# Re-laying the state as rows for three of four chunks by VectorE block transposes and a DRAM round trip instead of TensorE transposes

A Trainium2 kernel in raw Bass, reviewed for correctness before it was run.

## The reference

~~~python
import numpy as np
import jax
import jax.numpy as jnp
def _softmax(x, axis=-1):
    return jax.nn.softmax(x, axis=axis)
def _gelu(x):
    return jax.nn.gelu(x, approximate=True)
def _silu(x):
    return jax.nn.silu(x)
def _sigmoid(x):
    return jax.nn.sigmoid(x)
def _layernorm(x, axis=-1, eps=1e-05):
    m = jnp.mean(x, axis=axis, keepdims=True)
    v = jnp.var(x, axis=axis, keepdims=True)
    return (x - m) / jnp.sqrt(v + eps)
def _scatter_add(tgt, idx, src, axis=0):
    return tgt.at[idx].add(src)
def _segment_sum(src, seg, n):
    return jax.ops.segment_sum(src, seg, n)
kernel_name = 'mk_adj_resnorm_d1_adj_r2_d5c88d'
def setup_inputs(seed: int=0):
    np.random.seed(seed)
    _w = jnp.asarray
    def _rec_inputs():
        import jax
        import jax.numpy as jnp
        _gk = jax.random.key(seed)
        x = -0.0005207 + 1.001 * jax.random.normal(jax.random.fold_in(_gk, 1), (2048, 256), jnp.float32)
        _a = jax.random.bernoulli(jax.random.fold_in(_gk, 2), 0.00390625, (2048, 2048))
        _a = jnp.logical_or(_a, jnp.swapaxes(_a, -1, -2))
        _a = jnp.logical_or(_a, jnp.eye(2048, dtype=bool))
        adj = _a.astype(jnp.int32)
        return (x, adj)
    x, adj = _rec_inputs()
    def _L0_gnn_setup():
        import jax, jax.numpy as jnp
        import numpy as np
        N = 2048
        STATE_DIM = 256
        OUTPUT_DIM = 256
        N_STEPS = 5
        W_STD = 0.02
        def _lin_params(key, out_dim, in_dim):
            W = jax.random.normal(key, (out_dim, in_dim), dtype=jnp.float32) * W_STD
            b = jnp.zeros((out_dim,), dtype=jnp.float32)
            return (W, b)
        key = jax.random.key(seed)
        ks = jax.random.split(key, 10)
        prop_state = jax.random.normal(ks[0], (N, STATE_DIM), dtype=jnp.float32)
        A = jax.random.randint(ks[1], (N, N), 0, 2, dtype=jnp.int64)
        in_W, in_b = _lin_params(ks[2], STATE_DIM, STATE_DIM)
        out_W, out_b = _lin_params(ks[3], STATE_DIM, STATE_DIM)
        r_W, r_b = _lin_params(ks[4], STATE_DIM, 3 * STATE_DIM)
        z_W, z_b = _lin_params(ks[5], STATE_DIM, 3 * STATE_DIM)
        h_W, h_b = _lin_params(ks[6], STATE_DIM, 3 * STATE_DIM)
        o1_W, o1_b = _lin_params(ks[7], STATE_DIM, STATE_DIM)
        o2_W, o2_b = _lin_params(ks[8], OUTPUT_DIM, STATE_DIM)
        return {'prop_state': prop_state, 'A': A, 'in_W': in_W, 'in_b': in_b, 'out_W': out_W, 'out_b': out_b, 'r_W': r_W, 'r_b': r_b, 'z_W': z_W, 'z_b': z_b, 'h_W': h_W, 'h_b': h_b, 'o1_W': o1_W, 'o1_b': o1_b, 'o2_W': o2_W, 'o2_b': o2_b}
    _L0_gnn_all = _L0_gnn_setup()
    _L0_gnn_in = {k: v for k, v in _L0_gnn_all.items() if k in ('in_W', 'in_b', 'out_W', 'out_b', 'r_W', 'r_b', 'z_W', 'z_b', 'h_W', 'h_b', 'o1_W', 'o1_b', 'o2_W', 'o2_b')}
    del _L0_gnn_all
    return {'x': x, 'adj': adj, 'L0_gnn_in_W': _L0_gnn_in['in_W'], 'L0_gnn_in_b': _L0_gnn_in['in_b'], 'L0_gnn_out_W': _L0_gnn_in['out_W'], 'L0_gnn_out_b': _L0_gnn_in['out_b'], 'L0_gnn_r_W': _L0_gnn_in['r_W'], 'L0_gnn_r_b': _L0_gnn_in['r_b'], 'L0_gnn_z_W': _L0_gnn_in['z_W'], 'L0_gnn_z_b': _L0_gnn_in['z_b'], 'L0_gnn_h_W': _L0_gnn_in['h_W'], 'L0_gnn_h_b': _L0_gnn_in['h_b'], 'L0_gnn_o1_W': _L0_gnn_in['o1_W'], 'L0_gnn_o1_b': _L0_gnn_in['o1_b'], 'L0_gnn_o2_W': _L0_gnn_in['o2_W'], 'L0_gnn_o2_b': _L0_gnn_in['o2_b']}
def reference(x, adj, L0_gnn_in_W, L0_gnn_in_b, L0_gnn_out_W, L0_gnn_out_b, L0_gnn_r_W, L0_gnn_r_b, L0_gnn_z_W, L0_gnn_z_b, L0_gnn_h_W, L0_gnn_h_b, L0_gnn_o1_W, L0_gnn_o1_b, L0_gnn_o2_W, L0_gnn_o2_b):
    import jax
    import jax.numpy as jnp
    def _L0_gnn_ref(prop_state, A, in_W, in_b, out_W, out_b, r_W, r_b, z_W, z_b, h_W, h_b, o1_W, o1_b, o2_W, o2_b):
        import jax, jax.numpy as jnp
        import numpy as np
        N = 2048
        STATE_DIM = 256
        OUTPUT_DIM = 256
        N_STEPS = 5
        W_STD = 0.02
        def _lin_params(key, out_dim, in_dim):
            W = jax.random.normal(key, (out_dim, in_dim), dtype=jnp.float32) * W_STD
            b = jnp.zeros((out_dim,), dtype=jnp.float32)
            return (W, b)
        Af = A.astype(prop_state.dtype)
        AfT = Af.T
        state = prop_state
        for _ in range(N_STEPS):
            s_in = state @ in_W.T + in_b
            s_out = state @ out_W.T + out_b
            a_in = Af @ s_in
            a_out = AfT @ s_out
            a = jnp.concatenate([a_in, a_out, state], axis=-1)
            r = jax.nn.sigmoid(a @ r_W.T + r_b)
            z = jax.nn.sigmoid(a @ z_W.T + z_b)
            joined = jnp.concatenate([a_in, a_out, r * state], axis=-1)
            h_hat = jnp.tanh(joined @ h_W.T + h_b)
            state = (1.0 - z) * state + z * h_hat
        out = jnp.tanh(state @ o1_W.T + o1_b) @ o2_W.T + o2_b
        return out
    x = _layernorm(x + _L0_gnn_ref(x, adj, L0_gnn_in_W, L0_gnn_in_b, L0_gnn_out_W, L0_gnn_out_b, L0_gnn_r_W, L0_gnn_r_b, L0_gnn_z_W, L0_gnn_z_b, L0_gnn_h_W, L0_gnn_h_b, L0_gnn_o1_W, L0_gnn_o1_b, L0_gnn_o2_W, L0_gnn_o2_b), axis=-1)
    return x
_drawn_inputs = setup_inputs
def setup_inputs(seed=0):
    import zlib
    import numpy as np
    out = dict(_drawn_inputs(seed))
    spreads = {'L0_gnn_in_b': (0.0, 0.298),
     'L0_gnn_out_b': (0.0, 0.1),
     'L0_gnn_r_b': (0.0, 2.0),
     'L0_gnn_z_b': (0.0, 2.0),
     'L0_gnn_h_b': (0.0, 0.8),
     'L0_gnn_o1_b': (0.0, 0.1),
     'L0_gnn_o2_b': (0.0, 0.1)}
    factors = {'L0_gnn_r_W': 200.0}
    for name, (base, spread) in spreads.items():
        noise = np.random.default_rng([zlib.crc32(name.encode()), seed]).standard_normal(out[name].shape)
        drawn = base * np.exp(spread * noise) if base else spread * noise
        out[name] = jnp.asarray(drawn.astype(out[name].dtype))
    for name, factor in factors.items():
        out[name] = (out[name] * factor).astype(out[name].dtype)
    return out
~~~

## The kernel before

This version passed the check below.

Parts that the change does not touch are left out, as marked.

~~~python
from contextlib import ExitStack
import concourse.bass as bass
from concourse import mybir
F32 = mybir.dt.float32
F32R = mybir.dt.float32r
I32 = mybir.dt.int32
U32 = mybir.dt.uint32
U16 = mybir.dt.uint16
U8 = mybir.dt.uint8
ALU = mybir.AluOpType
ACT = mybir.ActivationFunctionType
P = 128
CW = 512
EPS = 1e-5
N_STEPS = 5
MISMATCHES = 1 << 23
def wait(eng, sem, value):
    if not isinstance(value, int) or value > 0:
        eng.wait_ge(sem, value)
def fast_path(nc, block, flag, flag_ready, y_stored, x, adj, in_W, in_b, out_W, out_b, r_W, r_b, z_W, z_b, h_W, h_b,
              o1_W, o1_b, o2_W, o2_b, out):
    N, D = x.shape
    NB, NC, DB = N // P, N // CW, D // P
    BC = CW // P
    NG = 3
    R, Z, H = range(NG)
    HI, LO = range(2)
    NP = NB // 2
    RING, STAGES = 4, 3
    LEAD = RING
    LAST = N_STEPS - 1
    WARM_UP = 7
    S_GATE = NC * NG * DB
    GATE = NG * DB
    S_TWO, TWO = NC * DB, DB
    S_PAIR = NC * NP
    T_AT = {(2, 0): (0, 0), (2, 1): (0, 1), (2, 2): (1, 0), (2, 3): (1, 1), (3, 2): (2, 0), (3, 3): (2, 1)}
    FINAL_AT = {(2, 1): 0, (2, 2): 1, (3, 2): 2}
    with ExitStack() as ctx:
        def sb(name, shape, dt=F32):
            return ctx.enter_context(nc.sbuf_tensor(name, shape, dt))
        def sem(name):
            return ctx.enter_context(nc.semaphore(name))
# ... lines 44 to 46 left out
        ones_r = sb("ones_r", [P, P], F32R)
        rows = sb("rows", [P, 2, NB, D], F32R)
        stateT = sb("stateT", [P, DB, N])
        fold = sb("fold", [P, 2, DB, NG, D], F32R)
        own = sb("own", [P, 2, DB, NG, D], F32R)
# ... lines 52 to 79 left out
        NR = DB * NG * D
# ... lines 81 to 97 left out
        PACK = 8
        NPK = NB // PACK
        N_PACKS = 2 * NPK * (PACK - 1)
# ... lines 101 to 106 left out
        y = a8[:, 0:2, :, :].rearrange("p c b w -> p (c b w)").bitcast(F32).rearrange("p (b d) -> p b d", d=D)
        x_res = [r.rearrange("p (b d) -> p b d", d=D) for r in [res[:, c, :] for c in range(NC - 1)] + [deg_sum[:, :].bitcast(F32)]]
        fin_c = [[rows[:, part, :, :].rearrange("p b d -> p (b d)")[:, c * DB * CW:(c + 1) * DB * CW]
                  .rearrange("p (k w) -> p k w", k=DB) for part in (HI, LO)] for c in range(NC)]
        hid_c = [[ring[:, 2 * n + part] for part in (HI, LO)] for n in range(2)]
        bank = [ctx.enter_context(nc.psum_tensor(f"bank{i}", [P, CW], F32)) for i in range(8)]
        u_bank = bank[0:4]
        g_bank = bank[4:7]
        t_bank = bank[7]
        def turn_bank(k, h):
            return t_bank if h == 0 else u_bank[2] if k == NC - 1 else u_bank[0]
        out_bank = [bank[2:4], bank[4:6], bank[6:8], bank[2:4]]
        stage_loaded = [sem(f"f_stage_loaded{i}") for i in range(len(staged))]
# ... lines 120 to 149 left out
        check_read = sem("f_check_read")
        degree_read = sem("f_degree_read")
        agg_done = sem("f_agg_done")
        u_hi = sem("f_u_hi")
# ... lines 154 to 158 left out
        gate_read = sem("f_gate_read")
        gate_act = sem("f_gate_act")
        rs_ready = sem("f_rs_ready")
        rs_hi = sem("f_rs_hi")
        rs_lo = sem("f_rs_lo")
        turn_done = sem("f_turn_done")
        row_hi = sem("f_row_hi")
        row_lo = sem("f_row_lo")
        state_new = sem("f_state_new")
        chain = sem("f_chain")
        odd_link = sem("f_odd_link")
        odd_ready = sem("f_odd_ready")
        odd_done = sem("f_odd_done")
# ... lines 172 to 192 left out
        N_PREP = NG * 4 + 2
        PREP = [(k, 0) for k in (0, 1, "own")]
# ... lines 195 to 198 left out
        ACT_AHEAD = {("fold", 1): [("x", 0), ("x", 1)], ("o", 1): [("pair", 0), ("pair", 1)]}
        DVE_AHEAD = {("own", 0): [("degree", 0)], ("own", 1): [("degree", 1)], ("fold", 1): [("degree", 2), ("x", 0)],
# ... lines 201 to 206 left out
        BATCHES = [(0, NB - 2 * BC), (NB - 2 * BC, NB - BC), (NB - BC, NB)]
        BY_DVE = [NB - 6, NB - 4, NB - 2]
        BY_POOL = [2, 5, 9]
        starts = [c * BC for c in range(NC)] + [NB - BC // 2, NB]
        TREE = [NB // 2 * CW // 4 >> n for n in range(4)]
        @block.sync
        def _(sp):
            for g, w in enumerate((r_W, z_W, h_W)):
                sp.dma_start(gate_raw[g], w.rearrange("(b p) k -> p b k", p=P)).then_inc(w_loaded[g], 16)
                if g == 1:
                    for n, w in enumerate((in_W, out_W)):
                        sp.dma_start(lin_raw[:, n], w.rearrange("(b p) k -> p b k", p=P)).then_inc(lin_loaded, 16)
            sp.dma_start(x_raw, x_v).then_inc(x_loaded, 16)
            for n, w in enumerate((o1_W, o2_W)):
                sp.dma_start(o_raw[:, n], w.rearrange("(b p) k -> p b k", p=P)).then_inc(o_loaded, 16)
            for c in range(NC):
                for p in range(NP):
                    q = c * NP + p
                    slot, loads = slot_of(q)
                    if loads > 1:
                        before = slot if loads == 2 else q - STAGES
                        sp.wait_ge(pair_ready, before + 1)
                        sp.wait_ge(pair_stored, before + 1)
                    sp.dma_start(staged[slot], adj_v[:, 2 * p:2 * p + 2, c * CW:(c + 1) * CW]).then_inc(stage_loaded[slot], 16)
            for c in range(NC):
                if c == NC - 1:
                    sp.wait_ge(deg_part_ready, NC)
                sp.dma_start(x_res[c], x_v[:, c * BC:(c + 1) * BC, :]).then_inc(xr_loaded, 16)
            for a, b in zip(starts, starts[1:]):
                dve_blocks, pool_blocks = (sum(m < b for m in blocks) for blocks in (BY_DVE, BY_POOL))
                wait(sp, y_dve, dve_blocks)
                wait(sp, y_pool, pool_blocks)
                sp.wait_ge(y_act, b - dve_blocks - pool_blocks)
                sp.dma_start(out_v[:, a:b, :], y[:, a:b, :]).then_inc(y_stored, 16)
        @block.gpsimd
        def _(pool):
# ... lines 243 to 252 left out
            for c in range(NC):
                pool.wait_ge(pair_stored, (c + 1) * NP)
                pool.wait_ge(pair_ready, IN_SUMS + 1)
                wait(pool, deg_part_ready, c)
                for level, w in enumerate(TREE):
                    src = words[:, c, :] if level == 0 else deg_sum[:, :]
                    wait(pool, byte_sum, n)
                    add(deg_sum[:, 0:w], src[:, 0:w], src[:, w:2 * w], deg_summed if level == len(TREE) - 1 else byte_sum)
                    n += level < len(TREE) - 1
            pool.wait_ge(o2_b_loaded, 16)
            pool.wait_ge(xr_loaded, 16 * NC)
            for b in range(NB // 2):
                pool.wait_ge(pair_ready, S_PAIR + 8 * (b + 1))
                xr = x_res[b // 2][:, b % 2 * 2:b % 2 * 2 + 2, :]
                nc.gpsimd.tensor_tensor(xr, xr, o2_bb[:, :].unsqueeze(1).broadcast_to([P, 2, D]), ALU.add)\
                    .then_inc(residual_ready, 1)
            def low(out_, in_, hi_, s):
                nc.gpsimd.tensor_tensor(out_, in_, hi_.bitcast(F32), ALU.subtract).then_inc(s, 1)
            def split_hidden(c):
# ... lines 272 to 276 left out
            pool.wait_ge(gate_act, N_STEPS * S_GATE)
            nc.gpsimd.tensor_tensor(tmp[:, e, :], gates[:, H, e, :], old, ALU.subtract).then_inc(pool_chain, 1)
            pool.wait_ge(pool_chain, 1)
            nc.gpsimd.tensor_tensor(tmp[:, e, :], tmp[:, e, :], gates[:, Z, e, :], ALU.mult).then_inc(pool_chain, 1)
            pool.wait_ge(pool_chain, 2)
            nc.gpsimd.tensor_tensor(old, old, tmp[:, e, :], ALU.add).then_inc(state_new_pool, 1)
# ... lines 283 to 291 left out
        def _(pe):
            def three(out_, wh, wl, vh, vl, first, last):
                nc.tensor.matmul(out_, wh, vh, start=first, stop=False)
                nc.tensor.matmul(out_, wh, vl, start=False, stop=False)
                return nc.tensor.matmul(out_, wl, vh, start=False, stop=last)
            def check_turn(n):
                pe.wait_ge(pack_f_ready, n + 1)
                wait(pe, check_read, n)
                for b in range(BC):
                    last = nc.tensor.transpose(t_bank[:, b * P:(b + 1) * P], pack_f[:, n % 2, b * P:(b + 1) * P], ident[:, :])
                last.then_inc(check_done, 1)
            def degrees(c):
                pe.wait_ge(deg_part_ready, c + 1)
                if c == NC - 1:
                    pe.wait_ge(row_lo, sum(k[0] < c for k in T_AT))
                nc.tensor.matmul(t_bank[:, :], ones_r[:, :], deg_part[:, :], start=True, stop=True).then_inc(degree_done, 1)
            def turn(t, k, h, first=False):
                wait(pe, state_new, t * S_TWO + (k + 1) * TWO)
                wait(pe, row_lo, t * S_TWO + 2 * k + h - 1)
                if first:
                    pe.wait_ge(degree_read, NC if k == 2 else NC - 1)
                for j in range(2):
                    for d in range(DB):
                        b = k * BC + 2 * h + j
                        last = nc.tensor.transpose(turn_bank(k, h)[:, (j * DB + d) * P:(j * DB + d + 1) * P],
                                                   stateT[:, d, b * P:(b + 1) * P], ident[:, :])
                last.then_inc(turn_done, 1)
            def aggregate(t, c, first=False):
                wait(pe, u_lo, t * S_TWO + (c - 1) * TWO)
                if first:
                    pe.wait_ge(x_read, min(NC * DB, (c + 1) * TWO))
                elif c == 0:
                    pe.wait_ge(row_lo, (t - 1) * S_TWO + 2 * (NC - 1))
                for p in range(NP):
                    pe.wait_ge(pair_ready, t * S_PAIR + c * NP + p + 1)
                    if c == 0 and not first:
                        if p == 4:
                            turn(t - 1, NC - 1, 0)
                        if p == 5:
                            turn(t - 1, NC - 1, 1)
                        pe.wait_ge(row_lo, (t - 1) * S_TWO + p + 1)
                    if c == 0 and first:
                        pe.wait_ge(x_split, p // 2 + 1)
                    for jj in range(2):
                        j = 2 * p + jj
                        for d in range(DB):
                            for part in (HI, LO):
                                last = nc.tensor.matmul(u_bank[2 * (c % 2) + d][:, :], rows[:, part, j, d * P:(d + 1) * P],
                                                        ring[:, p % RING, jj, :], start=(j == 0 and part == HI),
                                                        stop=(j == NB - 1 and part == LO))
                            if j == NB - 1 and d == 0:
                                last.then_inc(agg_done, 1)
                    last.then_inc(pair_used, 1)
            def gate_chunk(t, c, first=False, last_step=False):
                if first:
                    if c == 0:
                        pe.wait_ge(x_read, NC * DB)
                    degrees(c)
                pe.wait_ge(st_lo, t * S_TWO + (c + 1) * TWO)
                for s in range(2 * DB):
                    g, e = s // DB, s % DB
                    wait(pe, gate_read, t * S_GATE + c * GATE + s - 2)
                    own_part(g_bank[s % 3], g, e, st_c)
                    if (c, s) in T_AT and not last_step:
                        turn(t, *T_AT[c, s], first)
                    if last_step and c < NPK:
                        check_turn(c * NC + s)
                    if last_step and (c, s) == (NPK, 1):
                        count_odd()
                    if s == 0:
                        pe.wait_ge(u_lo, t * S_TWO + (c + 1) * TWO)
                    fold_part(g_bank[s % 3], g, e, False).then_inc(gate_done, 1)
                for e in range(DB):
                    s = 2 * DB + e
                    wait(pe, gate_read, t * S_GATE + c * GATE + s - 2)
                    last = fold_part(g_bank[s % 3], H, e, True)
                last.then_inc(u_used, 1)
                if last_step and c == NC - 1:
                    hidden(1)
                pe.wait_ge(rs_lo, t * S_TWO + (c + 1) * TWO)
                for e in range(DB):
                    own_part(g_bank[(2 * DB + e) % 3], H, e, rs_c, True).then_inc(gate_done, 1)
            def own_part(b, g, e, v, last=False):
                for k in range(DB):
                    m = three(b[:, :], own[:, HI, k, g, e * P:(e + 1) * P], own[:, LO, k, g, e * P:(e + 1) * P],
                              v[:, HI, k, :], v[:, LO, k, :], k == 0 and not last, k == DB - 1 and last)
                return m
            def fold_part(b, g, e, first):
# ... lines 380 to 382 left out
                return m
            def step(t, first=False):
                aggregate(t, 0, first)
                aggregate(t, 1, first)
# ... lines 387 to 400 left out
            def prepare():
                for n, (kind, g) in enumerate(PREP):
                    b_ = prep_bank(n)
                    wait(pe, prep_read, n - 7)
                    if kind == "fold":
                        if g == 0:
# ... lines 407 to 428 left out
            def hidden(c):
# ... lines 430 to 435 left out
                for e in range(DB):
                    wait(pe, hid_act, (c - 1) * DB + e + 1)
                    for k in range(DB):
                        last = three(u_bank[e][:, :], o_w[:, HI, 0, k, e * P:(e + 1) * P], o_w[:, LO, 0, k, e * P:(e + 1) * P],
                                     v[HI][:, k, :], v[LO][:, k, :], k == 0, k == DB - 1)
                    last.then_inc(hid_done, 1)
            def output(c):
                pe.wait_ge(hid_lo, DB + c)
                wait(pe, hid_lo_pool, c)
                if c == 1:
                    pe.wait_ge(gate_read, N_STEPS * S_GATE)
# ... lines 447 to 480 left out
        def _(act):
            def high(out_, in_, s):
                nc.scalar.activation(out_, in_, ACT.Copy).then_inc(s, 1)
            def expand_staged(c, p):
                q = c * NP + p
                wait(act, pair_used, q + 1 - RING)
                slot, loads = slot_of(q)
                act.wait_ge(stage_loaded[slot], 16 * loads)
                high(ring[:, p % RING], staged[slot], pair_ready)
            def split_u(t, c, d):
                if d == 0:
                    act.wait_ge(agg_done, t * NC + c + 1)
                else:
                    act.wait_ge(pair_used, t * S_PAIR + (c + 1) * NP)
                wait(act, u_used, t * NC + c)
                high(u_c[:, HI, d, :], u_bank[2 * (c % 2) + d][:, :], u_hi)
            def split_state(t, c, e):
                if not (isinstance(t, int) and t == 0):
                    act.wait_ge(state_new, (t - 1) * S_TWO + c * TWO + e + 1)
                wait(act, gate_done, t * S_GATE + (c - 1) * GATE + 2 * DB)
                high(st_c[:, HI, e, :], stateT[:, e, c * CW:(c + 1) * CW], st_hi)
            def row_high(t, k, h):
                act.wait_ge(turn_done, t * S_TWO + 2 * k + h + 1)
                b = k * BC + 2 * h
                high(rows[:, HI, b:b + 2, :].rearrange("p b d -> p (b d)"), turn_bank(k, h)[:, :], row_hi)
            def gate(t, c, s):
                act.wait_ge(gate_read, t * S_GATE + c * GATE + s + 1)
                g, e = s // DB, s % DB
                nc.scalar.activation(gates[:, g, e, :], gates[:, g, e, :], ACT.Tanh if g == H else ACT.Sigmoid,
                                     bias=bias[:, g, e:e + 1]).then_inc(gate_act, 1)
            def rs_high(t, c, e):
                wait(act, gate_done, t * S_GATE + c * GATE)
                act.wait_ge(rs_ready, t * S_TWO + c * TWO + e + 1)
                high(rs_c[:, HI, e, :], tmp[:, e, :], rs_hi)
            def gate_chunk(t, c, first, last):
                if first and c < NC - 1:
                    degree_part(c)
                for s in range(GATE):
                    if (c, s) in T_AT and not last:
                        row_high(t, *T_AT[c, s])
                    gate(t, c, s)
                    if s < DB:
                        rs_high(t, c, s)
                    if last and (c, s) in FINAL_AT:
                        final_split(FINAL_AT[c, s])
                    if s < DB:
                        continue
                    if first and c + 2 < NC and s < 2 * DB:
                        expand_staged(c + 2, 2 * (s - DB))
                        expand_staged(c + 2, 2 * (s - DB) + 1)
                    if c == NC - 2 and s == 2 * DB - 1:
                        if first:
                            degree_part(NC - 1)
                        for e in range(DB):
                            split_state(t, NC - 1, e)
                        for d in range(DB):
                            split_u(t, NC - 1, d)
                    if last and (c, s) == (NC - 2, GATE - 1):
                        hidden(0)
                    if last and (c, s) == (NC - 1, 2 * DB - 1):
                        hidden(1)
            def degree_part(c):
                act.wait_ge(deg_summed, c + 1)
                wait(act, degree_done, c)
                high(deg_part[:, :], deg_sum[:, 0:TREE[-1]].bitcast(U8), deg_part_ready)
            def final_split(c):
                for e in range(DB):
                    if (c, e) == (NC - 1, 1):
                        act.wait_ge(state_new_pool, 1)
                    else:
                        act.wait_ge(state_new, LAST * S_TWO + c * TWO + e + 1)
                    high(fin_c[c][HI][:, e, :], stateT[:, e, c * CW:(c + 1) * CW], fin_hi)
            def hidden(c):
                hid = stateT[:, :, c * CW:(c + 1) * CW]
                for e in range(DB):
                    act.wait_ge(hid_done, c * DB + e + 1)
                    nc.scalar.activation(hid[:, e, :], u_bank[e][:, :], ACT.Tanh, bias=bias[:, NG, e:e + 1]).then_inc(hid_act, 1)
                for e in range(DB):
                    act.wait_ge(hid_act, c * DB + e + 1)
                    wait(act, o_done, (c - 1) * (BC // 2))
                    high(hid_c[c % 2][HI][:, e, :], hid[:, e, :], hid_hi)
            def aggregate(t, c, first):
# ... lines 563 to 569 left out
            def step(t, first=False, last=False):
                if first:
                    for m in range(DB):
                        turned_x(m)
                    for m in range(2, NC):
                        x_high(m)
                    for p in range(DB, NP):
                        expand_staged(0, p)
                        turned_x(p)
                    act.wait_ge(x_read, NC * DB)
                    for p in range(LEAD):
                        expand_staged(1, p)
                else:
                    for h in range(2):
                        row_high(t - 1, NC - 1, h)
                aggregate(t, 1, first)
                for c in range(NC):
                    gate_chunk(t, c, first, last)
                    if c + 2 < NC:
                        aggregate(t, c + 2, first)
            def prepare():
                for n, (kind, g) in enumerate(PREP):
                    if kind in ("own", "fold", "o"):
                        dst = o_w[:, HI, g] if kind == "o" else (own if kind == "own" else fold)[:, HI, :, g, :]
                        act.wait_ge(prep_done, n + 1)
                        high(dst, prep_bank(n)[:, :].rearrange("p (k d) -> p k d", d=D), prep_hi)
                    for what, m in ACT_AHEAD.get((kind, g), ()):
                        if what == "x":
                            x_high(m)
# ... lines 599 to 634 left out
        def _(dve):
            def low(out_, in_, hi_, s):
                nc.vector.tensor_tensor(out_, in_, hi_.bitcast(F32), ALU.subtract).then_inc(s, 1)
            def expand(t, c, p):
                wait(dve, pair_used, t * S_PAIR + c * NP + p + 1 - RING)
                nc.vector.tensor_copy(ring[:, p % RING], a8[:, c, 2 * p:2 * p + 2, :]).then_inc(pair_ready, 1)
            def store_pair(c, p):
# ... lines 642 to 646 left out
                if q in (NP // 2, NP):
                    dve.wait_ge(pair_ready, (IN_CHUNK_0 if q < NP else IN_CHUNK_1) + 1)
                    dve.wait_ge(pair_stored, (IN_CHUNK_0 if q < NP else IN_CHUNK_1) + 1)
                nc.vector.tensor_scalar(a8[:, c, 2 * p:2 * p + 2, :], staged[slot].bitcast(U32), 1.0, 0.0,
                                        ALU.mult, ALU.max, accum_out=above[:, q:q + 1]).then_inc(pair_stored, 1)
            def pack(i):
# ... lines 653 to 658 left out
                else:
                    acc = pack_cols[:, :, g, :]
                    first, block = (a8[:, b // BC, :, b % BC * P:(b % BC + 1) * P].bitcast(U32) for b in (PACK * g + PACK - 1, m))
                wait(dve, packed, i)
                nc.vector.scalar_tensor_tensor(out=acc, in0=first if k == PACK - 2 else acc, scalar=1, in1=block,
                                               op0=ALU.logical_shift_left, op1=ALU.bitwise_or).then_inc(packed, 1)
            def check_expand(n):
                wait(dve, check_done, n - 1)
                nc.vector.tensor_copy(pack_f[:, n % 2, :], rows_u8[:, n // NC, n % NC, :]).then_inc(pack_f_ready, 1)
            def check(n):
                dve.wait_ge(check_done, n + 1)
                wait(dve, check_read, n)
                nc.vector.scalar_tensor_tensor(
                    out=scratch.rearrange("p (b q) -> p b q", b=BC), in0=t_bank[:, :].rearrange("p (b q) -> p b q", b=BC),
# ... lines 673 to 679 left out
            def split_u(t, c, d):
                dve.wait_ge(u_hi, t * S_TWO + c * TWO + d + 1)
                low(u_c[:, LO, d, :], u_bank[2 * (c % 2) + d][:, :], u_c[:, HI, d, :], u_lo)
            def split_state(t, c, e):
                dve.wait_ge(st_hi, t * S_TWO + c * TWO + e + 1)
                low(st_c[:, LO, e, :], stateT[:, e, c * CW:(c + 1) * CW], st_c[:, HI, e, :], st_lo)
            def row_low(t, k, h):
                dve.wait_ge(row_hi, t * S_TWO + 2 * k + h + 1)
                b = k * BC + 2 * h
                low(rows[:, LO, b:b + 2, :].rearrange("p b d -> p (b d)"), turn_bank(k, h)[:, :],
                    rows[:, HI, b:b + 2, :].rearrange("p b d -> p (b d)"), row_lo)
            def gate(t, c, s):
                g, e = s // DB, s % DB
                dve.wait_ge(gate_done, t * S_GATE + c * GATE + s + 1)
                nc.vector.scalar_tensor_tensor(out=gates[:, g, e, :], in0=degree[:, c * CW:(c + 1) * CW],
                                               scalar=deg_w[:, g, e:e + 1], in1=g_bank[s % 3][:, :],
                                               op0=ALU.mult, op1=ALU.add).then_inc(gate_read, 1)
            def rs(t, c, e):
                dve.wait_ge(gate_act, t * S_GATE + c * GATE + e + 1)
                nc.vector.tensor_tensor(tmp[:, e, :], gates[:, R, e, :], stateT[:, e, c * CW:(c + 1) * CW],
                                        ALU.mult).then_inc(rs_ready, 1)
            def rs_low(t, c, e):
                dve.wait_ge(rs_hi, t * S_TWO + c * TWO + e + 1)
                low(rs_c[:, LO, e, :], tmp[:, e, :], rs_c[:, HI, e, :], rs_lo)
            def update(t, c):
                old = [stateT[:, e, c * CW:(c + 1) * CW] for e in range(DB)]
                n = 2 * (t * S_TWO + c * TWO)
                for e in range(DB):
                    dve.wait_ge(gate_act, t * S_GATE + c * GATE + H * DB + e + 1)
                    nc.vector.tensor_tensor(tmp[:, e, :], gates[:, H, e, :], old[e], ALU.subtract).then_inc(chain, 1)
                for e in range(DB):
                    dve.wait_ge(chain, n + e + 1)
                    nc.vector.tensor_tensor(tmp[:, e, :], tmp[:, e, :], gates[:, Z, e, :], ALU.mult).then_inc(chain, 1)
                for e in range(DB):
                    dve.wait_ge(chain, n + DB + e + 1)
                    nc.vector.tensor_tensor(old[e], old[e], tmp[:, e, :], ALU.add).then_inc(state_new, 1)
            def gate_chunk(t, c, first, last):
                if c + 2 < NC:
                    ahead = (t, c + 2, first)
                elif c == NC - 2 and not last:
                    ahead = (t + 1, 0, False)
                else:
                    ahead = None
                def next_pair(p):
                    if ahead:
                        pair(ahead[0], ahead[1], p, ahead[2])
                def turned(s):
                    if (c, s) in T_AT and not last:
                        row_low(t, *T_AT[c, s])
                def final(s):
                    if last and (c, s) in FINAL_AT:
                        final_split(FINAL_AT[c, s])
                    if last and (c, s) == (NC - 1, 0):
                        split_hidden(0)
                def last_check(s):
                    if last and c < NPK:
                        n = c * NC + s
                        check(n)
                        if n + 2 < NPK * NC:
                            check_expand(n + 2)
                if first:
                    dve.wait_ge(degree_done, c + 1)
                    nc.vector.tensor_copy(degree[:, c * CW:(c + 1) * CW], t_bank[:, :]).then_inc(degree_read, 1)
                    dve.wait_ge(degree_read, c + 1)
                if c == NC - 1:
                    update(t, c - 1)
                turned(0)
                last_check(0)
                gate(t, c, 0)
                final(0)
                next_pair(0)
                rs(t, c, 0)
                turned(1)
                last_check(1)
                gate(t, c, 1)
                rs_low(t, c, 0)
                rs(t, c, 1)
                final(1)
                next_pair(1)
                if last and c == NPK:
                    odd_flag()
                last_check(2)
                gate(t, c, 2)
                turned(2)
                rs_low(t, c, 1)
                final(2)
                next_pair(2)
                turned(3)
                last_check(3)
                gate(t, c, 3)
                next_pair(3)
                if c == NC - 2:
                    for e in range(DB):
                        split_state(t, NC - 1, e)
                    for d in range(DB):
                        split_u(t, NC - 1, d)
                gate(t, c, 4)
                gate(t, c, 5)
            def aggregate(t, c, first):
                if c >= 2:
                    update(t, c - 2)
                for n in range(2 * DB):
                    pair(t, c, LEAD + n, first)
                    if n < DB:
                        split_u(t, c - 1, n)
                    else:
                        split_state(t, c - 1, n - DB)
                    i = ((t - 1) * (NC - 1) + c - 1) * 2 * DB + n
                    if 0 <= i < N_PACKS:
                        if i == 0:
                            dve.wait_ge(pair_stored, S_PAIR)
                        pack(i)
            def step(t, first=False, last=False):
                if first:
                    for p in range(NP):
                        store_pair(0, p)
                    for p in range(LEAD):
                        store_pair(1, p)
                else:
                    update(t - 1, NC - 1)
                    expand(t, 0, 4)
                    expand(t, 0, 5)
                    row_low(t - 1, NC - 1, 0)
                    expand(t, 0, 6)
                    row_low(t - 1, NC - 1, 1)
                    expand(t, 0, 7)
                    for p in range(LEAD):
                        expand(t, 1, p)
                aggregate(t, 1, first)
# ... lines 809 to 812 left out
                for c in range(NC):
                    gate_chunk(t, c, first, last)
                    if last and c == NPK - 1:
                        odd_count()
                    if c + 2 < NC:
# ... lines 818 to 837 left out
            def degree_weight(g):
# ... lines 839 to 841 left out
                for e in range(DB):
                    wait(dve, deg_w_ready, g * DB + e)
                    nc.vector.scalar_tensor_tensor(
                        out=deg_scratch, in0=gate_raw[g][:, e, 0:2 * D], scalar=1.0, in1=lin_bb.rearrange("p n d -> p (n d)"),
# ... lines 846 to 872 left out
            def update_first(t, c):
                old = stateT[:, 0, c * CW:(c + 1) * CW]
                n = 2 * (t * S_TWO + c * TWO)
                dve.wait_ge(gate_act, t * S_GATE + c * GATE + H * DB + 1)
                nc.vector.tensor_tensor(tmp[:, 0, :], gates[:, H, 0, :], old, ALU.subtract).then_inc(chain, 1)
                dve.wait_ge(chain, n + 1)
                nc.vector.tensor_tensor(tmp[:, 0, :], tmp[:, 0, :], gates[:, Z, 0, :], ALU.mult).then_inc(chain, 1)
                dve.wait_ge(chain, n + 2)
                nc.vector.tensor_tensor(old, old, tmp[:, 0, :], ALU.add).then_inc(state_new, 1)
            def mean_and_variance(c, between=None):
                dve.wait_ge(residual_ready, 2 * (c + 1))
# ... lines 884 to 920 left out
def general_path(nc, block, flag, flag_ready, fast_stored, fast_stores, x, adj, in_W, in_b, out_W, out_b, r_W, r_b, z_W, z_b, h_W, h_b,
                 o1_W, o1_b, o2_W, o2_b, out):
    N, D = x.shape
    NB = N // P
    NC = N // CW
    DB = D // P
    BC = CW // P
    NG = 3
    KB = NG * DB
    R, Z, H = range(NG)
    with ExitStack() as ctx:
        def sb(name, shape, dt=F32):
            return ctx.enter_context(nc.sbuf_tensor("g_" + name, shape, dt))
        def pb(name, shape, dt=F32):
            return ctx.enter_context(nc.psum_tensor("g_" + name, shape, dt))
        def sem(name):
            return ctx.enter_context(nc.semaphore("g_" + name))
        a_dram = nc.dram_tensor("a_dram", [N, N], F32, kind="Internal").ap()
        at_dram = nc.dram_tensor("at_dram", [N, N], F32, kind="Internal").ap()
# ... lines 940 to 997 left out
        LOADS = 4 + 3 + 1 + 2 + 1 + 1
# ... lines 999 to 1180 left out
        def _(dve):
            dve.wait_ge(flag_ready, 1)
            with dve.If(dve.value_load(flag, min_val=0, max_val=MISMATCHES) != 0):
# ... lines 1184 to 1197 left out
                for d in range(DB):
                    for c in range(NC):
                        dve.wait_ge(prep_done, n + 1)
                        nc.vector.tensor_copy(stateT[:, d, c * CW:(c + 1) * CW], bank[n % 8][:, :]).then_inc(prep_copied, 1)
                        n += 1
                nc.vector.tensor_tensor(xb[:, :, :], xb[:, :, :], o2_bb[:, :].unsqueeze(1).broadcast_to([P, NB, D]), ALU.add).then_inc(xb_ready, 1)
# ... lines 1204 to 1210 left out
                with dve.Fori(0, N_STEPS) as t:
# ... lines 1212 to 1214 left out
                    with dve.Fori(0, NC) as c:
# ... lines 1216 to 1219 left out
                        for e in range(DB):
                            dve.wait_ge(gate_read, 1 + q * NG * DB + e + 1)
                            nc.vector.tensor_tensor(rs[:, e, :], gates[:, R, e, :], stateT[:, e, bass.ds(c * CW, CW)], ALU.mult).then_inc(rs_ready, 1)
                        for e in range(DB):
                            se = stateT[:, e, bass.ds(c * CW, CW)]
                            u = 2 * (q * DB + e)
                            dve.wait_ge(gate_read, 1 + q * NG * DB + H * DB + e + 1)
                            nc.vector.tensor_tensor(tmp[:, e, :], gates[:, H, e, :], se, ALU.subtract).then_inc(link, 1)
                            dve.wait_ge(link, u + 1)
                            nc.vector.tensor_tensor(tmp[:, e, :], tmp[:, e, :], gates[:, Z, e, :], ALU.mult).then_inc(link, 1)
                            dve.wait_ge(link, u + 2)
                            nc.vector.tensor_tensor(se, se, tmp[:, e, :], ALU.add).then_inc(state_ready, 1)
                link0 = 2 * N_STEPS * NC * DB
                LN = 2 * BC + 1 + 2
# ... lines 1234 to 1253 left out
def gnn_kernel(nc, *args):
    with (nc.sbuf_tensor("flag", [1, 1], I32) as flag, nc.semaphore("flag_ready") as flag_ready,
          nc.semaphore("fast_stored") as fast_stored, nc.Block() as block):
        fast_stores = fast_path(nc, block, flag[:, :], flag_ready, fast_stored, *args)
        general_path(nc, block, flag[:, :], flag_ready, fast_stored, fast_stores, *args)
_INS = ["x", "adj"] + ["L0_gnn_" + n for n in ("in_W", "in_b", "out_W", "out_b", "r_W", "r_b", "z_W", "z_b", "h_W", "h_b",
                                              "o1_W", "o1_b", "o2_W", "o2_b")]
def kernel(**inputs):
# ... lines 1262 to 1267 left out
    for name in _INS:
        a = _np.ascontiguousarray(inputs[name])
        arrays[f"in_{name}_dram"] = a
        args.append(nc.dram_tensor(f"in_{name}_dram", a.shape, _mybir.dt.from_np(a.dtype), kind="ExternalInput").ap())
    out = nc.dram_tensor("out_0_dram", inputs["x"].shape, _mybir.dt.float32, kind="ExternalOutput").ap()
# ... lines 1273 to 1276 left out
~~~

## The change

After each propagation step the transposed state must be laid out again as node rows for the next aggregation. The change takes that work off TensorE for chunks 0 to 2. VectorE transposes 32x32 blocks into the idle tanh-gate buffer, SyncE stores the result to an internal DRAM tensor and loads it back, block-permuted, into the low half of `rows`. ScalarE and VectorE then split it into high and low parts in place. Chunk 3 keeps its TensorE transpose, and the split work moves to later points in the step.

~~~diff
--- before.py
+++ after.py
@@ -33,9 +33,9 @@
     S_GATE = NC * NG * DB
     GATE = NG * DB
     S_TWO, TWO = NC * DB, DB
     S_PAIR = NC * NP
-    T_AT = {(2, 0): (0, 0), (2, 1): (0, 1), (2, 2): (1, 0), (2, 3): (1, 1), (3, 2): (2, 0), (3, 3): (2, 1)}
+    BY_DMA = NC - 1
     FINAL_AT = {(2, 1): 0, (2, 2): 1, (3, 2): 2}
     with ExitStack() as ctx:
         def sb(name, shape, dt=F32):
             return ctx.enter_context(nc.sbuf_tensor(name, shape, dt))
@@ -109,8 +109,11 @@
         fin_c = [[rows[:, part, :, :].rearrange("p b d -> p (b d)")[:, c * DB * CW:(c + 1) * DB * CW]
                   .rearrange("p (k w) -> p k w", k=DB) for part in (HI, LO)] for c in range(NC)]
         hid_c = [[ring[:, 2 * n + part] for part in (HI, LO)] for n in range(2)]
         bank = [ctx.enter_context(nc.psum_tensor(f"bank{i}", [P, CW], F32)) for i in range(8)]
+        SQ, NQ = 32, P // 32
+        turned_T = gates[:, H, :, :].rearrange("p e w -> p (e w)").rearrange("p (c b e d) -> p c b e d", c=NQ, b=BC, e=DB)
+        turned_dram = nc.dram_tensor("turned_dram", [BY_DMA, NQ, SQ, NQ, BC * DB, SQ], F32, kind="Internal").ap()
         u_bank = bank[0:4]
         g_bank = bank[4:7]
         t_bank = bank[7]
         def turn_bank(k, h):
@@ -161,8 +164,11 @@
         rs_ready = sem("f_rs_ready")
         rs_hi = sem("f_rs_hi")
         rs_lo = sem("f_rs_lo")
         turn_done = sem("f_turn_done")
+        turned = sem("f_turned")
+        turn_stored = [sem(f"f_turn_stored{k}") for k in range(BY_DMA)]
+        rows_loaded = [sem(f"f_rows_loaded{k}") for k in range(BY_DMA)]
         row_hi = sem("f_row_hi")
         row_lo = sem("f_row_lo")
         state_new = sem("f_state_new")
         chain = sem("f_chain")
@@ -210,8 +216,21 @@
         starts = [c * BC for c in range(NC)] + [NB - BC // 2, NB]
         TREE = [NB // 2 * CW // 4 >> n for n in range(4)]
         @block.sync
         def _(sp):
+            def turn_store(t, k):
+                sp.wait_ge(turned, DB * (t * BY_DMA + k + 1))
+                wait(sp, rows_loaded[k], 16 * NQ * NQ * t)
+                sp.dma_start(turned_dram[k].rearrange("r a c m d -> (r a) (c m d)"),
+                             turned_T.rearrange("p c b e d -> p (c b e d)")).then_inc(turn_stored[k], 16)
+            def turn_load(t, k):
+                sp.wait_ge(turn_stored[k], 16 * (t + 1))
+                sp.wait_ge(pair_used, (t + 1) * S_PAIR)
+                for n in range(NQ):
+                    for r in range(NQ):
+                        sp.dma_start(rows[n * SQ:(n + 1) * SQ, LO, k * BC:(k + 1) * BC, :].bitcast(F32)
+                                     .rearrange("a b (e r d) -> a (b e) r d", e=DB, r=NQ)[:, :, r, :],
+                                     turned_dram[k, r, :, n]).then_inc(rows_loaded[k], 16)
             for g, w in enumerate((r_W, z_W, h_W)):
                 sp.dma_start(gate_raw[g], w.rearrange("(b p) k -> p b k", p=P)).then_inc(w_loaded[g], 16)
                 if g == 1:
                     for n, w in enumerate((in_W, out_W)):
@@ -221,18 +240,32 @@
                 sp.dma_start(o_raw[:, n], w.rearrange("(b p) k -> p b k", p=P)).then_inc(o_loaded, 16)
             for c in range(NC):
                 for p in range(NP):
                     q = c * NP + p
+                    if (c, p) == (NC - 1, NP // 2):
+                        turn_store(0, 0)
                     slot, loads = slot_of(q)
                     if loads > 1:
                         before = slot if loads == 2 else q - STAGES
                         sp.wait_ge(pair_ready, before + 1)
                         sp.wait_ge(pair_stored, before + 1)
                     sp.dma_start(staged[slot], adj_v[:, 2 * p:2 * p + 2, c * CW:(c + 1) * CW]).then_inc(stage_loaded[slot], 16)
+            turn_store(0, 1)
+            for k in range(2):
+                turn_load(0, k)
+            turn_store(0, 2)
+            turn_load(0, 2)
             for c in range(NC):
                 if c == NC - 1:
                     sp.wait_ge(deg_part_ready, NC)
                 sp.dma_start(x_res[c], x_v[:, c * BC:(c + 1) * BC, :]).then_inc(xr_loaded, 16)
+            for t in range(1, LAST):
+                for k in range(2):
+                    turn_store(t, k)
+                for k in range(2):
+                    turn_load(t, k)
+                turn_store(t, 2)
+                turn_load(t, 2)
             for a, b in zip(starts, starts[1:]):
                 dve_blocks, pool_blocks = (sum(m < b for m in blocks) for blocks in (BY_DVE, BY_POOL))
                 wait(sp, y_dve, dve_blocks)
                 wait(sp, y_pool, pool_blocks)
@@ -301,16 +334,13 @@
                     last = nc.tensor.transpose(t_bank[:, b * P:(b + 1) * P], pack_f[:, n % 2, b * P:(b + 1) * P], ident[:, :])
                 last.then_inc(check_done, 1)
             def degrees(c):
                 pe.wait_ge(deg_part_ready, c + 1)
-                if c == NC - 1:
-                    pe.wait_ge(row_lo, sum(k[0] < c for k in T_AT))
                 nc.tensor.matmul(t_bank[:, :], ones_r[:, :], deg_part[:, :], start=True, stop=True).then_inc(degree_done, 1)
-            def turn(t, k, h, first=False):
+            def turn(t, k, h):
                 wait(pe, state_new, t * S_TWO + (k + 1) * TWO)
                 wait(pe, row_lo, t * S_TWO + 2 * k + h - 1)
-                if first:
-                    pe.wait_ge(degree_read, NC if k == 2 else NC - 1)
+                pe.wait_ge(degree_read, NC)
                 for j in range(2):
                     for d in range(DB):
                         b = k * BC + 2 * h + j
                         last = nc.tensor.transpose(turn_bank(k, h)[:, (j * DB + d) * P:(j * DB + d + 1) * P],
@@ -351,10 +381,8 @@
                 for s in range(2 * DB):
                     g, e = s // DB, s % DB
                     wait(pe, gate_read, t * S_GATE + c * GATE + s - 2)
                     own_part(g_bank[s % 3], g, e, st_c)
-                    if (c, s) in T_AT and not last_step:
-                        turn(t, *T_AT[c, s], first)
                     if last_step and c < NPK:
                         check_turn(c * NC + s)
                     if last_step and (c, s) == (NPK, 1):
                         count_odd()
@@ -499,11 +527,16 @@
                     act.wait_ge(state_new, (t - 1) * S_TWO + c * TWO + e + 1)
                 wait(act, gate_done, t * S_GATE + (c - 1) * GATE + 2 * DB)
                 high(st_c[:, HI, e, :], stateT[:, e, c * CW:(c + 1) * CW], st_hi)
             def row_high(t, k, h):
-                act.wait_ge(turn_done, t * S_TWO + 2 * k + h + 1)
                 b = k * BC + 2 * h
-                high(rows[:, HI, b:b + 2, :].rearrange("p b d -> p (b d)"), turn_bank(k, h)[:, :], row_hi)
+                if k < BY_DMA:
+                    act.wait_ge(rows_loaded[k], 16 * NQ * NQ * (t + 1))
+                    raw = rows[:, LO, b:b + 2, :].rearrange("p b d -> p (b d)").bitcast(F32)
+                else:
+                    act.wait_ge(turn_done, t * 2 + h + 1)
+                    raw = turn_bank(k, h)[:, :]
+                high(rows[:, HI, b:b + 2, :].rearrange("p b d -> p (b d)"), raw, row_hi)
             def gate(t, c, s):
                 act.wait_ge(gate_read, t * S_GATE + c * GATE + s + 1)
                 g, e = s // DB, s % DB
                 nc.scalar.activation(gates[:, g, e, :], gates[:, g, e, :], ACT.Tanh if g == H else ACT.Sigmoid,
@@ -515,10 +548,10 @@
             def gate_chunk(t, c, first, last):
                 if first and c < NC - 1:
                     degree_part(c)
                 for s in range(GATE):
-                    if (c, s) in T_AT and not last:
-                        row_high(t, *T_AT[c, s])
+                    if c == NC - 1 and s in (2, 3) and not last:
+                        row_high(t, 1, s - 2)
                     gate(t, c, s)
                     if s < DB:
                         rs_high(t, c, s)
                     if last and (c, s) in FINAL_AT:
@@ -538,8 +571,11 @@
                     if last and (c, s) == (NC - 2, GATE - 1):
                         hidden(0)
                     if last and (c, s) == (NC - 1, 2 * DB - 1):
                         hidden(1)
+                if c == NC - 2 and not last:
+                    for h in range(2):
+                        row_high(t, 0, h)
             def degree_part(c):
                 act.wait_ge(deg_summed, c + 1)
                 wait(act, degree_done, c)
                 high(deg_part[:, :], deg_sum[:, 0:TREE[-1]].bitcast(U8), deg_part_ready)
@@ -579,10 +615,11 @@
                     act.wait_ge(x_read, NC * DB)
                     for p in range(LEAD):
                         expand_staged(1, p)
                 else:
-                    for h in range(2):
-                        row_high(t - 1, NC - 1, h)
+                    for k in (NC - 2, NC - 1):
+                        for h in range(2):
+                            row_high(t - 1, k, h)
                 aggregate(t, 1, first)
                 for c in range(NC):
                     gate_chunk(t, c, first, last)
                     if c + 2 < NC:
@@ -685,13 +722,16 @@
                 low(st_c[:, LO, e, :], stateT[:, e, c * CW:(c + 1) * CW], st_c[:, HI, e, :], st_lo)
             def row_low(t, k, h):
                 dve.wait_ge(row_hi, t * S_TWO + 2 * k + h + 1)
                 b = k * BC + 2 * h
-                low(rows[:, LO, b:b + 2, :].rearrange("p b d -> p (b d)"), turn_bank(k, h)[:, :],
+                lo = rows[:, LO, b:b + 2, :].rearrange("p b d -> p (b d)")
+                low(lo, lo.bitcast(F32) if k < BY_DMA else turn_bank(k, h)[:, :],
                     rows[:, HI, b:b + 2, :].rearrange("p b d -> p (b d)"), row_lo)
             def gate(t, c, s):
                 g, e = s // DB, s % DB
                 dve.wait_ge(gate_done, t * S_GATE + c * GATE + s + 1)
+                if g == H and c > 0 and t < LAST:
+                    dve.wait_ge(turn_stored[c - 1], 16 * (t + 1))
                 nc.vector.scalar_tensor_tensor(out=gates[:, g, e, :], in0=degree[:, c * CW:(c + 1) * CW],
                                                scalar=deg_w[:, g, e:e + 1], in1=g_bank[s % 3][:, :],
                                                op0=ALU.mult, op1=ALU.add).then_inc(gate_read, 1)
             def rs(t, c, e):
@@ -712,8 +752,15 @@
                     nc.vector.tensor_tensor(tmp[:, e, :], tmp[:, e, :], gates[:, Z, e, :], ALU.mult).then_inc(chain, 1)
                 for e in range(DB):
                     dve.wait_ge(chain, n + DB + e + 1)
                     nc.vector.tensor_tensor(old[e], old[e], tmp[:, e, :], ALU.add).then_inc(state_new, 1)
+            def turn_state(t, k):
+                n = 2 * (t * S_TWO + k * TWO)
+                for e in range(DB):
+                    dve.wait_ge(chain, n + 2 * DB)
+                    dve.wait_ge(state_new, t * S_TWO + k * TWO + e + 1)
+                    nc.vector.transpose(turned_T[:, :, :, e, :].rearrange("p c b d -> p b c d"),
+                                        stateT[:, e, k * CW:(k + 1) * CW].rearrange("p (b c d) -> p b c d", b=BC, c=NQ)).then_inc(turned, 1)
             def gate_chunk(t, c, first, last):
                 if c + 2 < NC:
                     ahead = (t, c + 2, first)
                 elif c == NC - 2 and not last:
@@ -722,11 +769,11 @@
                     ahead = None
                 def next_pair(p):
                     if ahead:
                         pair(ahead[0], ahead[1], p, ahead[2])
-                def turned(s):
-                    if (c, s) in T_AT and not last:
-                        row_low(t, *T_AT[c, s])
+                def rows_low(k, h):
+                    if c == NC - 1 and not last:
+                        row_low(t, k, h)
                 def final(s):
                     if last and (c, s) in FINAL_AT:
                         final_split(FINAL_AT[c, s])
                     if last and (c, s) == (NC - 1, 0):
@@ -742,30 +789,32 @@
                     nc.vector.tensor_copy(degree[:, c * CW:(c + 1) * CW], t_bank[:, :]).then_inc(degree_read, 1)
                     dve.wait_ge(degree_read, c + 1)
                 if c == NC - 1:
                     update(t, c - 1)
-                turned(0)
+                    if not last:
+                        turn_state(t, c - 1)
                 last_check(0)
                 gate(t, c, 0)
                 final(0)
                 next_pair(0)
                 rs(t, c, 0)
-                turned(1)
+                rows_low(0, 0)
                 last_check(1)
                 gate(t, c, 1)
                 rs_low(t, c, 0)
                 rs(t, c, 1)
                 final(1)
                 next_pair(1)
+                rows_low(0, 1)
                 if last and c == NPK:
                     odd_flag()
                 last_check(2)
                 gate(t, c, 2)
-                turned(2)
+                rows_low(1, 0)
                 rs_low(t, c, 1)
                 final(2)
                 next_pair(2)
-                turned(3)
+                rows_low(1, 1)
                 last_check(3)
                 gate(t, c, 3)
                 next_pair(3)
                 if c == NC - 2:
@@ -777,8 +826,10 @@
                 gate(t, c, 5)
             def aggregate(t, c, first):
                 if c >= 2:
                     update(t, c - 2)
+                    if t < LAST:
+                        turn_state(t, c - 2)
                 for n in range(2 * DB):
                     pair(t, c, LEAD + n, first)
                     if n < DB:
                         split_u(t, c - 1, n)
@@ -797,9 +848,11 @@
                         store_pair(1, p)
                 else:
                     update(t - 1, NC - 1)
                     expand(t, 0, 4)
+                    row_low(t - 1, NC - 2, 0)
                     expand(t, 0, 5)
+                    row_low(t - 1, NC - 2, 1)
                     row_low(t - 1, NC - 1, 0)
                     expand(t, 0, 6)
                     row_low(t - 1, NC - 1, 1)
                     expand(t, 0, 7)
~~~

## The check

The check is the build for the chip, then a run in the instruction-level simulator with its race detector on. The run must end, and the outputs must be finite and agree with the reference within bounds. The ways it can end:

A. it passes
B. a data race: two accesses to the same memory (SBUF, PSUM or DRAM) that nothing orders, a PSUM bank conflict among them
C. a semaphore race: a wait that different increments can meet, or an increment or clear that is not ordered with a wait and can change what the wait sees
D. deadlock or hang: instructions wait on each other for ever, whether the build finds the cycle, the simulator stops, or the run times out
E. NaN or inf turns up in an output or on the way
F. wrong values: finite, but they differ from the reference by more than the check allows
G. a read of memory that was never written or still holds another tile's data, or an access out of bounds
H. the build refuses the kernel: no space, an operand or instruction that the hardware rules do not allow, or a check of the builder such as low-precision accumulation
I. the chip stops the program with an error

## The review, before the run

Constants: NB=16, NC=4, DB=2, NP=8, RING=4, S_TWO=8, S_PAIR=32, BY_DMA=3.

**Layout: safe.** A 32x32 block transpose puts node b·128+c·32+a, feature e·128+r·32+d at partition r·32+a, position (c,b,e,d). The load takes `turned_dram[k, r, :, n]` to partitions n·32+a, and `(b e)` merges because e·128 nests in b·256. F32 goes to F32 through the bitcast, so the DMA does not cast.

**`gates[:, H]` as staging: safe.**
- `turn_state` waits `chain >= n + 2*DB`, so both subtractions have finished reading the tanh gate.
- It waits `state_new` for each e before reading `stateT`.
- The next writer, `gate(t, c, 4)`, waits `turn_stored[c - 1] >= 16*(t+1)`, after the store has read the buffer.
- `gate(t, 0, 4)` is covered by the wait in `gate(t-1, 3, 4)`.

**`turned_dram` and `rows[LO]`: safe.** The store waits for 256·t on `rows_loaded[k]`, from 16 loads of 16. The load waits `pair_used >= (t+1)*32`, when every matmul of step t that reads `rows` is done. ScalarE waits for the full 256·(t+1).

**SyncE order in step 0: safe.** `turn_store(0, 0)` sits before load (3,4). Loads (3,0..3) need pairs only up to (3,0), which are stored and expanded before `gate(0, 1, 4)` blocks. `turn_load(0, *)` needs `aggregate(0, 3)`, which does not need those loads.

**Counts: consistent.** `turn_done` is now 2 per step and its wait is `t * 2 + h + 1`. `row_hi` and `row_lo` keep 8 per step, in order k=0..3 on both engines.

**Banks: safe.** `t_bank` is used by `degrees` in step 0 and then by the k=3 turn, which waits `degree_read >= NC`. `u_bank[2]` is released by the `u_lo` waits.

**Least trust: the start of `aggregate(t, 0)` for t ≥ 1.** The rows of chunk 2 used to be split in `gate_chunk(t-1, 3)`, so `row_lo` stood at 8(t-1)+6 when that chunk ended. Now `gate_chunk` splits only k=0 and k=1, leaving 8(t-1)+4. The k=2 calls moved to the next step:

`update(t - 1, NC - 1)`, `expand(t, 0, 4)`, `row_low(t - 1, NC - 2, 0)`, `expand(t, 0, 5)`, `row_low(t - 1, NC - 2, 1)`.

TensorE's `aggregate` is not in the diff. Before its pair loop it still has:

`elif c == 0: pe.wait_ge(row_lo, (t - 1) * S_TWO + 2 * (NC - 1))`

With t=1:
- TensorE waits for `row_lo >= 6` before any matmul of pair 0. The count is 4, from (0,0), (0,1), (1,0), (1,1).
- VectorE reaches `expand(1, 0, 4)`, which waits `pair_used >= 32 + 0 + 4 + 1 - 4 = 33`. Step 0 made 32, and the 33rd comes from pair 0 of that same `aggregate(1, 0)`.
- `row_low(0, 2, 0)` and `row_low(0, 2, 1)`, which would raise `row_lo` to 5 and 6, stand behind that expand, and the second also behind `expand(1, 0, 5)`.

VectorE runs in program order, so nothing breaks the cycle. ScalarE may finish `row_high(0, 2, *)`, but then waits for `turn_done` from the p == 4 turn inside the blocked aggregate. SyncE then waits for `turned` of step 1.

The per-pair wait `row_lo >= (t-1)*8 + p + 1` would suit the new order: pairs 0 to 3 need only 4. The older bulk wait guarded `u_bank[0]`, the bank of the h=1 turns for k<3, which no longer run. It now asks for two splits that cannot have happened.

**Remaining doubts.** The 4-D fp32 `nc.vector.transpose` access pattern and seven more semaphores could trouble the build. Numerics match the earlier split, since it is the same fp32 data in the same high/low form.

Chances: A 4%, B 4%, C 1%, D 84%, E 1%, F 2%, G 1%, H 3%, I 0%.

Forecast: D

## The result

The version deadlocked.

~~~text
DeadlockException: Deadlock detected!
simulate(): machine quiescent with 30 timeline(s) still parked — deadlock:
  core 0 I-208: parked on SemWait { wait: SyncWait { sync_type: semaphore, id: 156, ant_name: Some("f_turned"), wait_mode: sem_ge_imm, wait_value: Some(8), wait_reg: None }, receive_overhead_ns: 0 }
  core 0 I-3200: parked on SemWait { wait: SyncWait { sync_type: semaphore, id: 155, ant_name: Some("f_turn_done"), wait_mode: sem_ge_reg, wait_value: None, wait_reg: Some("Activation_tmp_3197") }, receive_overhead_ns: 8 }
  core 0 I-3202: parked on DeviceAcquire { device: Engine { engine: Activation, component: WAIT_STAGE }, role: OTHER, parts: DeviceParts { mask: 65535, mode: 0 } }
  core 0 I-3985: parked on SemWait { wait: SyncWait { sync_type: semaphore, id: 139, ant_name: Some("f_pair_used"), wait_mode: sem_ge_imm, wait_value: Some(33), wait_reg: None }, receive_overhead_ns: 7 }
  core 0 I-3987: parked on DeviceAcquire { device: Engine { engine: DVE, component: WAIT_STAGE }, role: OTHER, parts: DeviceParts { mask: 65535, mode: 0 } }
  core 0 I-3989: parked on DeviceAcquire { device: Engine { engine: DVE, component: WAIT_STAGE }, role: OTHER, parts: DeviceParts { mask: 65535, mode: 0 } }
  core 0 I-3991: parked on DeviceAcquire { device: Engine { engine: DVE, component: WAIT_STAGE }, role: OTHER, parts: DeviceParts { mask: 65535, mode: 0 } }
  core 0 I-3993: parked on DeviceAcquire { device: Engine { engine: DVE, component: WAIT_STAGE }, role: OTHER, parts: DeviceParts { mask: 65535, mode: 0 } }
  core 0 I-3995: parked on DeviceAcquire { device: Engine { engine: DVE, component: WAIT_STAGE }, role: OTHER, parts: DeviceParts { mask: 65535, mode: 0 } }
  core 0 I-3997: parked on DeviceAcquire { device: Engine { engine: DVE, component: WAIT_STAGE }, role: OTHER, parts: DeviceParts { mask: 65535, mode: 0 } }
  core 0 I-3999: parked on DeviceAcquire { device: Engine { engine: DVE, component: WAIT_STAGE }, role: OTHER, parts: DeviceParts { mask: 65535, mode: 0 } }
  core 0 I-4001: parked on DeviceAcquire { device: Engine { engine: DVE, component: WAIT_STAGE }, role: OTHER, parts: DeviceParts { mask: 65535, mode: 0 } }
  core 0 I-4009: parked on DeviceAcquire { device: Engine { engine: DVE, component: ISSUE_QUEUE }, role: OTHER, parts: DeviceParts { mask: 65535, mode: 0 } }
  core 0 I-468: parked on SemWait { wait: SyncWait { sync_type: semaphore, id: 138, ant_name: Some("f_pair_ready"), wait_mode: sem_ge_imm, wait_value: Some(40), wait_reg: None }, receive_overhead_ns: 35 }
  core 
~~~

## The repair

A later version passed the same check. Against the failing version:

~~~diff
--- before.py
+++ after.py
@@ -344,20 +344,18 @@
                     for d in range(DB):
                         b = k * BC + 2 * h + j
                         last = nc.tensor.transpose(turn_bank(k, h)[:, (j * DB + d) * P:(j * DB + d + 1) * P],
                                                    stateT[:, d, b * P:(b + 1) * P], ident[:, :])
                 last.then_inc(turn_done, 1)
             def aggregate(t, c, first=False):
                 wait(pe, u_lo, t * S_TWO + (c - 1) * TWO)
                 if first:
                     pe.wait_ge(x_read, min(NC * DB, (c + 1) * TWO))
-                elif c == 0:
-                    pe.wait_ge(row_lo, (t - 1) * S_TWO + 2 * (NC - 1))
                 for p in range(NP):
                     pe.wait_ge(pair_ready, t * S_PAIR + c * NP + p + 1)
                     if c == 0 and not first:
                         if p == 4:
                             turn(t - 1, NC - 1, 0)
                         if p == 5:
                             turn(t - 1, NC - 1, 1)
                         pe.wait_ge(row_lo, (t - 1) * S_TWO + p + 1)
                     if c == 0 and first:
~~~

## Why

**The fault.** The change moved the two row splits of chunk 2 behind an instruction that TensorE can release only after those splits are done.

With N_STEPS of 5 and four chunks, `row_lo` rises by 8 for the rows of each step but the last, two per chunk k. Before the change, `T_AT` placed six splits, k = 0, 1 and 2, inside `gate_chunk`, so `row_lo` stood at 6 when step 0's last chunk ended. The change leaves only `rows_low(0, 0)`, `rows_low(0, 1)`, `rows_low(1, 0)` and `rows_low(1, 1)` there, so it stands at 4. The k = 2 splits moved into `step(t)`.

TensorE in `aggregate(1, 0)`, in code order:

1. `pe.wait_ge(row_lo, (t - 1) * S_TWO + 2 * (NC - 1))`, which is `row_lo >= 6`.
2. The pair loop. Pair 0 raises `pair_used` from 32 to 33, and the chunk 3 turns come at p == 4 and p == 5.

VectorE in `step(1)`, in code order:

1. `update(t - 1, NC - 1)`.
2. `expand(t, 0, 4)`, which waits for `pair_used >= 32 + 0 + 4 + 1 - 4 = 33`.
3. `row_low(t - 1, NC - 2, 0)`, which would make `row_lo` 5.
4. `expand(t, 0, 5)`, which waits for 34.
5. `row_low(t - 1, NC - 2, 1)`, which would make `row_lo` 6.

TensorE is held at its item 1 until VectorE's item 5. VectorE is held at its item 2 until pair 0 inside TensorE's item 2.

**The message.** An instruction is parked on `f_pair_used` with value 33. Among the `expand` waits, only t = 1, c = 0, p = 4 gives 33. The DVE entries at `WAIT_STAGE` and `ISSUE_QUEUE` queue on that engine.

The other rows fit as consequences:

- `f_turned` at 8 is `turn_store(1, 0)`, DB * (3 + 0 + 1). Step 0 supplies 6, and the next increments come later in VectorE's code.
- `f_turn_done` on Activation fits `row_high(0, 3, 0)`, fed by the turn at p == 4, which stands after TensorE's blocked wait.
- `f_pair_ready` at 40 fits GpSimd's `S_PAIR + 8 * (b + 1)` at b = 0.

**The repair.** It deletes the two lines `elif c == 0:` and `pe.wait_ge(row_lo, (t - 1) * S_TWO + 2 * (NC - 1))`, and nothing else.

TensorE then enters the loop. The per-pair wait on `row_lo`, `pe.wait_ge(row_lo, (t - 1) * S_TWO + p + 1)`, asks for 1 to 4 at pairs 0 to 3, which the count of 4 meets. Pair 0 gives 33, `expand(1, 0, 4)` runs and the first k = 2 split gives 5. Pair 1 gives 34, `expand(1, 0, 5)` runs and the second gives 6. Pairs 4 and 5 need 5 and 6, as do the chunk 3 turns just before them.

This is a cure. `row_low(k, h)` fills blocks 4k + 2h and the next, exactly the two that pair 2k + h reads, so the per-pair wait covers the data. The deleted wait also kept `aggregate` from overwriting `u_bank[0]` while the h = 1 turns of k < 3 were being read there. Those turns are gone; the remaining ones use `t_bank` and `u_bank[2]`, while `aggregate(t, 0)` writes `u_bank[0]` and `u_bank[1]`. The repaired version passed with the race detector on.

Issuing both k = 2 `row_low` calls before `expand(t, 0, 4)` should also break the cycle (not run).

**Not settled.** The tool text is cut off before any row for TensorE's `f_row_lo` wait. Activation's wait value sits in a register, so its trip is not printed.

## On a chip

The chip would hang too: the two waits form a cycle in two in-order instruction streams, so neither semaphore can advance whatever the timing. This rests on the code's order and on the Trainium skill's "Debugging Trainium Hangs", which lists an unsatisfiable set of semaphore waits among the causes of a kernel hang; no chip run is shown.

## The review in hindsight

The review forecast D and named the cause. The deciding step was to recount `row_lo` at the end of step 0 after the splits had moved: "Now `gate_chunk` splits only k=0 and k=1, leaving 8(t-1)+4." It then set that 4 against a wait outside the diff, `pe.wait_ge(row_lo, (t - 1) * S_TWO + 2 * (NC - 1))`, which asks for 6.

Its second number, `pair_used >= 33`, is the value in the tool's message. The downstream waits it predicted also appear there: Activation on `f_turn_done`, and `f_turned` at 8, SyncE's wait for step 1.

It also said why the wait had become unnecessary, since it guarded `u_bank[0]` for turns that no longer run, and that the per-pair wait "would suit the new order". The repair deletes that wait and keeps the per-pair one. The run shows no real flaw in the review.

## What to carry to other kernels

When a change moves the instructions that increment a semaphore to a later place, list every wait on that semaphore, those outside the diff included, and recount the value it can have when each wait is reached. Then check that no moved increment which a wait needs to reach its value stands behind an instruction on its own engine that needs, directly or through another engine, progress which the waiting engine makes only after that wait. A bulk wait placed before a loop may have guarded a use of a buffer that the new version no longer makes; if a finer wait inside the loop covers the data, the bulk wait can become the only thing that closes the cycle.
